# A change to a kernel

A Trainium2 kernel in Tile. Each change is traced through the code before it is run; then its result is given, and at the end why.

## The inputs

From the reference program:

~~~python
kernel_name = 'mk_hybrid_d1_jaxref_r4_de6e15'
~~~

The reference program's inputs, by name, type and shape:

~~~text
L0_attn_a_x: float32 [8, 512, 256]
L0_attn_a_ln1_g: float32 [256]
L0_attn_a_ln1_b: float32 [256]
L0_attn_a_ln2_g: float32 [256]
L0_attn_a_ln2_b: float32 [256]
L0_attn_a_rms_w: float32 [256]
L0_attn_a_in_proj_w: float32 [256, 512]
L0_attn_a_conv_w: float32 [256, 4]
L0_attn_a_conv_b: float32 [256]
L0_attn_a_x_proj_w: float32 [256, 96]
L0_attn_a_dt_proj_w: float32 [64, 256]
L0_attn_a_dt_proj_b: float32 [256]
L0_attn_a_A_log: float32 [256, 16]
L0_attn_a_D_param: float32 [256]
L0_attn_a_out_proj_w: float32 [256, 256]
L0_attn_a_ffn_w1: float32 [256, 1024]
L0_attn_a_ffn_b1: float32 [1024]
L0_attn_a_ffn_w2: float32 [1024, 256]
L0_attn_a_ffn_b2: float32 [256]
L0_attn_b_w_att_val: float32 [16, 16, 16]
L0_attn_b_wv_w: float32 [256, 256]
L0_attn_b_wv_b: float32 [256]
L0_attn_b_out_w: float32 [256, 256]
L0_attn_b_out_b: float32 [256]
L0_ffn_wf: float32 [256, 256]
L0_ffn_uf: float32 [256, 256]
L0_ffn_bf: float32 [256]
L0_ffn_wi: float32 [256, 256]
L0_ffn_ui: float32 [256, 256]
L0_ffn_bi: float32 [256]
L0_ffn_wc: float32 [256, 256]
L0_ffn_uc: float32 [256, 256]
L0_ffn_bc: float32 [256]
L0_ffn_wo: float32 [256, 256]
L0_ffn_uo: float32 [256, 256]
L0_ffn_bo: float32 [256]
L0_ffn_in_c: float32 [256]
~~~

## The kernel

This version passes the check below.

~~~python
from contextlib import ExitStack
import concourse.bass as bass
import concourse.tile as tile
from concourse import mybir
from concourse._compat import with_exitstack
from concourse.bass import ts
from concourse.masks import make_identity
F32 = mybir.dt.float32
AF = mybir.ActivationFunctionType
ALU = mybir.AluOpType
AX = mybir.AxisListType
PSUM = bass.MemoryType.PSUM
P = 128
B = 8
L = 512
E = 256
KC = E // P
TC = L // P
NS = 16
CG = P // NS
UNITS = E // CG
QR = 4
KCONV = 4
R = 64
FF = 4 * E
FC = FF // P
H = 16
DH = E // H
HP = 32
HG = P // HP
G = H // HG
EPS = 1e-5
_VECS = [
    ("rms_w", KC),
    ("conv_b", KC),
    ("dt_b", KC),
    ("D", KC),
    ("g2", KC),
    ("b2", KC),
    ("ffn_b1", FC),
    ("bf", KC),
    ("bi", KC),
    ("bc", KC),
    ("in_c", KC),
    ("conv_w", KC * KCONV),
    ("wv_b", KC),
    ("A_log", UNITS),
]
_ROWS = ["ln1_g", "ln1_b", "ffn_b2"]
_ROWS2 = ["bo", "out_b"]
class Ctx:
    pass
def token_stats(cx, x, name):
    nc = cx.nc
    st = cx.small.tile([P, TC, 6], F32, tag="st", name=f"st_{name}")
    mv = cx.small.tile([P, TC, 2], F32, tag="mv", name=f"mv_{name}")
    for c in range(TC):
        nc.vector.bn_stats(st[:, c, :], x[:, c, :])
    for c in range(TC):
        nc.vector.bn_aggr(mv[:, c, :], st[:, c, :])
    return mv
def inv_sqrt(cx, v, scales, name):
    nc = cx.nc
    n = len(scales)
    ve = cx.small.tile([P, n, TC], F32, tag=f"ve{n}", name=f"ve_{name}")
    r = cx.small.tile([P, n, TC], F32, tag=f"rs{n}", name=f"rs_{name}")
    for i, (scale, eps) in enumerate(scales):
        nc.vector.tensor_scalar(ve[:, i, :], v, scale, eps, ALU.mult, ALU.add)
    nc.gpsimd.tensor_tensor(
        r.rearrange("p n c -> p (n c)"),
        ve.rearrange("p n c -> p (n c)"),
        cx.neg_half[:, : n * TC],
        ALU.pow,
    )
    return r
def layernorm_scales(cx, x, name, scales=((1.0, EPS),)):
    nc = cx.nc
    mv = token_stats(cx, x, name)
    neg = cx.small.tile([P, TC], F32, tag="neg", name=f"neg_{name}")
    nc.vector.tensor_scalar_mul(neg, mv[:, :, 0], -1.0)
    r = inv_sqrt(cx, mv[:, :, 1], scales, name)
    nb = cx.small.tile([P, len(scales), TC], F32, tag=f"nb{len(scales)}", name=f"nb_{name}")
    for i in range(len(scales)):
        nc.gpsimd.tensor_mul(nb[:, i, :], neg, r[:, i, :])
    return [(r[:, i, :], nb[:, i, :]) for i in range(len(scales))]
def normalize(cx, out, x, scales):
    r, nb = scales
    for c in range(TC):
        cx.nc.scalar.activation(
            out[:, c, :], x[:, c, :], AF.Identity, bias=nb[:, c : c + 1], scale=r[:, c : c + 1]
        )
def to_channels(cx, src, k, tag, name, bufs=None):
    ps = cx.psum.tile([P, L], F32, tag=tag, name=name, bufs=bufs)
    for c in range(TC):
        cx.nc.tensor.transpose(ps[:, ts(c, P)], src[:, c, ts(k, P)], cx.ident)
    return ps
def load_a(cx, w):
    nc, pool = cx.nc, cx.wa
    a = Ctx()
    nc.sync.dma_start(cx.X[0], w["x"][0].rearrange("(c p) d -> p c d", p=P))
    a.in_proj = pool.tile([P, KC, 2 * E], F32, name="w_in")
    nc.sync.dma_start(a.in_proj, w["in_proj"].rearrange("(k p) m -> p k m", p=P))
    nc.sync.dma_start(cx.X[1], w["x"][1].rearrange("(c p) d -> p c d", p=P))
    a.x_proj = pool.tile([P, KC, R + 2 * NS], F32, name="w_x")
    nc.sync.dma_start(a.x_proj, w["x_proj"].rearrange("(k p) m -> p k m", p=P))
    a.dt_proj = pool.tile([R, E], F32, name="w_dt")
    nc.sync.dma_start(a.dt_proj, w["dt_proj"])
    a.out_proj = pool.tile([P, KC, E], F32, name="w_op")
    nc.sync.dma_start(a.out_proj, w["out_proj"].rearrange("(k p) m -> p k m", p=P))
    a.w1 = pool.tile([P, KC, FF], F32, name="w_1")
    nc.sync.dma_start(a.w1, w["w1"].rearrange("(k p) m -> p k m", p=P))
    a.w2 = pool.tile([P, FC, E], F32, name="w_2")
    nc.sync.dma_start(a.w2, w["w2"].rearrange("(k p) m -> p k m", p=P))
    for b in (2, 3, 4):
        nc.sync.dma_start(cx.X[b], w["x"][b].rearrange("(c p) d -> p c d", p=P))
    nc.gpsimd.dma_start(cx.gw, w["gates"].rearrange("g (k p) m -> p g k m", p=P))
    a.A = pool.tile([P, UNITS], F32, name="neg_a")
    nc.scalar.activation(a.A, cx.v["A_log"], AF.Exp)
    nc.vector.tensor_scalar_mul(a.A, a.A, -1.0)
    a.sum = pool.tile([P, QR, HP], F32, name="sum")
    nc.gpsimd.memset(a.sum, 0.0)
    for r in range(QR):
        nc.vector.tensor_reduce(
            a.sum[:, r, r * CG : (r + 1) * CG],
            cx.ident.rearrange("p (c s) -> p c s", s=NS),
            AX.X,
            ALU.add,
        )
    return a
def mamba_in(cx, a, t, b):
    nc, v = cx.nc, cx.v
    n = f"a{b}"
    def stats():
        t.x = cx.X[b]
        t.outer, t.inner = layernorm_scales(cx, t.x, n, ((1.0, EPS), (1.0 + EPS, EPS * EPS)))
    def center():
        t.h = cx.tok.tile([P, TC, E], F32, tag="hh", bufs=1, name=f"h_{n}")
        normalize(cx, t.h, t.x, t.inner)
    def affine():
        nc.vector.tensor_mul(t.h, t.h, cx.rows3["ln1_g"])
        nc.vector.tensor_add(t.h, t.h, cx.rows3["ln1_b"])
    def square():
        t.ms = cx.small.tile([P, TC], F32, tag="ms", name=f"ms_{n}")
        sq = cx.ch.tile([P, E], F32, tag="sq", bufs=1, name=f"sq_{n}")
        for c in range(TC):
            nc.scalar.activation(sq, t.h[:, c, :], AF.Square, accum_out=t.ms[:, c : c + 1])
    def rms():
        t.rms = inv_sqrt(cx, t.ms, ((1.0 / E, EPS),), f"{n}_r")
    def outer():
        t.u = cx.tok.tile([P, TC, E], F32, tag="u", bufs=3, name=f"u_{n}")
        normalize(cx, t.u, t.x, t.outer)
    def residual():
        nc.vector.tensor_add(t.u, t.u, t.h)
    def scale():
        for c in range(TC):
            nc.scalar.activation(
                t.h[:, c, :], t.h[:, c, :], AF.Copy, scale=t.rms[:, 0, c : c + 1]
            )
        t.hT = cx.ch.tile([P, KC, L], F32, tag="T", bufs=3, name=f"hT_{n}")
        t.xi = cx.ch.tile([P, KC, KCONV - 1 + L], F32, tag="xi", bufs=1, name=f"xi_{n}")
        t.xc = cx.ch.tile([P, KC, L], F32, tag="xc", name=f"xc_{n}")
        t.zs = cx.ch.tile([P, KC, L], F32, tag="zs", name=f"zs_{n}")
        nc.gpsimd.memset(t.xi[:, :, 0 : KCONV - 1], 0.0)
    def turn(k):
        ps = to_channels(cx, t.h, k, "mm", f"ps_hT_{n}_{k}")
        nc.scalar.activation(t.hT[:, k, :], ps, AF.Copy, scale=v["rms_w"][:, k : k + 1])
    def proj(m):
        ps = cx.psum.tile([P, L], F32, tag="mm", name=f"ps_in_{n}_{m}")
        for k in range(KC):
            nc.tensor.matmul(
                ps, a.in_proj[:, k, ts(m, P)], t.hT[:, k, :], start=(k == 0), stop=(k == KC - 1)
            )
        if m < KC:
            nc.scalar.copy(t.xi[:, m, KCONV - 1 :], ps)
            nc.scalar.activation(
                t.xc[:, m, :],
                ps,
                AF.Identity,
                bias=v["conv_b"][:, m : m + 1],
                scale=v["conv_w"][:, (m + 1) * KCONV - 1 : (m + 1) * KCONV],
            )
        else:
            t.z = getattr(t, "z", []) + [ps]
    def conv(k):
        for j in range(KCONV - 1):
            nc.vector.scalar_tensor_tensor(
                t.xc[:, k, :],
                t.xi[:, k, j : j + L],
                v["conv_w"][:, k * KCONV + j : k * KCONV + j + 1],
                t.xc[:, k, :],
                ALU.mult,
                ALU.add,
            )
    def silu_z():
        for k, ps in enumerate(t.z):
            nc.scalar.activation(t.zs[:, k, :], ps, AF.Silu)
    def silu_x():
        nc.scalar.activation(t.xc, t.xc, AF.Silu)
    def xproj():
        ps = cx.psum.tile([P, L], F32, tag="mm", name=f"ps_x_{n}")
        for k in range(KC):
            nc.tensor.matmul(
                ps[: R + 2 * NS, :],
                a.x_proj[:, k, :],
                t.xc[:, k, :],
                start=(k == 0),
                stop=(k == KC - 1),
            )
        t.dbc = cx.ch.tile([R + 2 * NS, L], F32, tag="dbc", bufs=1, name=f"dbc_{n}")
        nc.scalar.copy(t.dbc, ps[: R + 2 * NS, :])
        t.bc_d = cx.dram.tile([2 * NS, L], F32, tag="bc", name=f"bc_{n}")
        nc.scalar.dma_start(t.bc_d, t.dbc[R : R + 2 * NS, :])
        t.dl = cx.ch.tile([P, KC, L], F32, tag="dl", bufs=1, name=f"dl_{n}")
        t.e = cx.tok.tile([P, KC, L], F32, tag="h", name=f"e_{n}")
    def dt(m):
        ps = cx.psum.tile([P, L], F32, tag="mm", name=f"ps_dt_{n}_{m}")
        nc.tensor.matmul(ps, a.dt_proj[:, ts(m, P)], t.dbc[:R, :], start=True, stop=True)
        bias = v["dt_b"][:, m : m + 1]
        nc.scalar.activation(t.dl[:, m, :], ps, AF.Relu, bias=bias)
        nc.scalar.activation(t.e[:, m, :], ps, AF.Abs, bias=bias)
    def rows():
        t.B = cx.bcast.tile([P, L], F32, tag="B", name=f"B_{n}")
        t.C = cx.bcast.tile([P, L], F32, tag="C", name=f"C_{n}")
        for i, to in enumerate((t.B, t.C)):
            nc.sync.dma_start(
                to, t.bc_d[i * NS : (i + 1) * NS, :].unsqueeze(0).to_broadcast([CG, NS, L])
            )
    def soft_exp():
        t.w = cx.tok.tile([P, KC, L], F32, tag="h", name=f"w_{n}")
        nc.scalar.activation(t.e, t.e, AF.Exp, scale=-1.0)
        nc.scalar.activation(t.w, t.e, AF.Identity, bias=cx.one)
    def soft_rest():
        nc.vector.scalar_tensor_tensor(t.e, t.w, -1.0, t.e, ALU.add, ALU.subtract)
        nc.vector.tensor_sub(t.dl, t.dl, t.e)
    def soft_ln():
        nc.scalar.activation(t.w, t.w, AF.Ln)
    def soft():
        nc.vector.tensor_add(t.dl, t.dl, t.w)
        t.dx = cx.ch.tile([P, KC, L], F32, tag="dx", bufs=1, name=f"dx_{n}")
        nc.vector.tensor_mul(t.dx, t.dl, t.xc)
    def store(what):
        d = cx.dram.tile([KC, P, L], F32, tag=what, name=f"{what}_dram_{n}")
        nc.sync.dma_start(d.rearrange("k p l -> p k l"), getattr(t, what))
        setattr(t, what + "_d", d)
    pieces = {
        f.__name__: f
        for f in (
            stats, center, affine, square, rms, outer, residual, scale, silu_z, silu_x, xproj,
            rows, soft_exp, soft_rest, soft_ln, soft,
        )
    }
    for what in ("dl", "dx"):
        pieces[f"store_{what}"] = lambda what=what: store(what)
    for name, f, count in (("turn", turn, KC), ("proj", proj, 2 * KC), ("conv", conv, KC), ("dt", dt, KC)):
        for i in range(count):
            pieces[f"{name}{i}"] = lambda f=f, i=i: f(i)
    return pieces
def unit_channels(u):
    return u // 16, u % 4, u // 4 % 4
def load_unit(cx, t, b, u, what):
    k, j, r = unit_channels(u)
    pair = getattr(t, what + "_rep")
    if u % 2 == 0:
        pair[u // 2] = cx.rep.tile(
            [P, 2, L], F32, tag=what, bufs=3, name=f"{what}_rep_a{b}_{u}"
        )
    c0 = j * HP + r * CG
    src = getattr(t, what + "_d")[k, c0 : c0 + CG, :]
    cx.nc.sync.dma_start(
        pair[u // 2][:, u % 2, :], src.unsqueeze(1).to_broadcast([CG, NS, L])
    )
def decay(cx, a, t, b, u):
    t.da[u] = cx.psum.tile([P, L], F32, tag="da", bufs=3, name=f"da_a{b}_{u}")
    cx.nc.scalar.activation(
        t.da[u], t.dl_rep[u // 2][:, u % 2, :], AF.Exp, scale=a.A[:, u : u + 1]
    )
def increments(cx, t, b, pair):
    t.bx[pair] = cx.scan.tile([P, 2, L], F32, tag="bx", bufs=2, name=f"bx_a{b}_{pair}")
    cx.nc.gpsimd.tensor_mul(
        t.bx[pair], t.dx_rep[pair], t.B.unsqueeze(1).to_broadcast([P, 2, L])
    )
def scan_pair(cx, t, b, pair):
    units = (2 * pair, 2 * pair + 1)
    hs = {}
    for u in units:
        hs[u] = cx.psum.tile([P, L], F32, tag="hs", name=f"hs_a{b}_{u}")
        cx.nc.vector.tensor_tensor_scan(
            hs[u], t.da[u], t.bx[pair][:, u % 2, :], 0.0, ALU.mult, ALU.add
        )
    for u in units:
        t.hc[u] = cx.scan.tile([P, L], F32, tag="hc", bufs=6, name=f"hc_a{b}_{u}")
        cx.nc.vector.tensor_mul(t.hc[u], hs[u], t.C)
def sum_states(cx, a, t, b, quad):
    k, r = quad // QR, quad % QR
    if r == 0:
        t.y[k] = cx.psum.tile([P, L], F32, tag="y", bufs=1, name=f"y_a{b}_{k}")
    for j in range(4):
        cx.nc.tensor.matmul(
            t.y[k][head(j), :],
            a.sum[:, r, :],
            t.hc[4 * quad + j],
            start=(r == 0),
            stop=(r == QR - 1),
        )
def mamba_out(cx, a, t, b):
    nc, v = cx.nc, cx.v
    n = f"o{b}"
    def gate_out(k):
        nc.vector.scalar_tensor_tensor(
            t.xc[:, k, :], t.xc[:, k, :], v["D"][:, k : k + 1], t.y[k], ALU.mult, ALU.add
        )
        nc.vector.tensor_mul(t.zs[:, k, :], t.zs[:, k, :], t.xc[:, k, :])
    def proj(i):
        c0 = 2 * i
        ps = cx.psum.tile([P, 2, E], F32, tag="mm", name=f"ps_op_{n}_{c0}")
        for i in range(2):
            for k in range(KC):
                nc.tensor.matmul(
                    ps[:, i, :],
                    t.zs[:, k, ts(c0 + i, P)],
                    a.out_proj[:, k, :],
                    start=(k == 0),
                    stop=(k == KC - 1),
                )
        t.proj[c0] = ps
    def add_proj():
        for c0, ps in t.proj.items():
            nc.vector.tensor_add(t.u[:, c0 : c0 + 2, :], t.u[:, c0 : c0 + 2, :], ps)
    def bias():
        nc.gpsimd.tensor_add(t.x, t.x, cx.rows3["ffn_b2"])
    def residual():
        nc.gpsimd.tensor_add(t.x, t.x, t.u)
    def stats():
        t.scales = layernorm_scales(cx, t.u, n)
    def norm():
        t.un = cx.tok.tile([P, TC, E], F32, tag="h", name=f"un_{n}")
        normalize(cx, t.un, t.u, t.scales[0])
        t.h2 = cx.ch.tile([P, KC, L], F32, tag="T", bufs=3, name=f"h2_{n}")
    def turn(k):
        ps = to_channels(cx, t.un, k, "mm", f"ps_h2_{n}_{k}")
        nc.scalar.activation(
            t.h2[:, k, :],
            ps,
            AF.Identity,
            bias=v["b2"][:, k : k + 1],
            scale=v["g2"][:, k : k + 1],
        )
    def up(i):
        half, m0 = i // 4, i % 4 * 2
        if m0 == 0:
            t.f = cx.ch.tile([P, FC, L // 2], F32, tag="f", bufs=1, name=f"f_{n}_{half}")
        ps = cx.psum.tile([P, 2, L // 2], F32, tag="mm", name=f"ps_f_{n}_{i}")
        for m in range(2):
            for k in range(KC):
                nc.tensor.matmul(
                    ps[:, m, :],
                    a.w1[:, k, ts(m0 + m, P)],
                    t.h2[:, k, ts(half, L // 2)],
                    start=(k == 0),
                    stop=(k == KC - 1),
                )
        for m in range(2):
            nc.scalar.activation(
                t.f[:, m0 + m, :],
                ps[:, m, :],
                AF.Relu,
                bias=v["ffn_b1"][:, m0 + m : m0 + m + 1],
            )
    def down(c):
        ps = cx.psum.tile([P, E], F32, tag="mm", name=f"ps_f2_{n}_{c}")
        for m in range(FC):
            nc.tensor.matmul(
                ps,
                t.f[:, m, ts(c % 2, P)],
                a.w2[:, m, :],
                start=(m == 0),
                stop=(m == FC - 1),
            )
        t.down[c] = ps
    def add(c):
        nc.vector.tensor_add(t.x[:, c, :], t.x[:, c, :], t.down[c])
    t.proj, t.down = {}, {}
    pieces = {f.__name__: f for f in (add_proj, bias, residual, stats, norm)}
    for name, f, count in (
        ("gate", gate_out, KC), ("proj", proj, 2), ("turn", turn, KC), ("up", up, 8),
        ("down", down, TC), ("add", add, TC),
    ):
        for i in range(count):
            pieces[f"{name}{i}"] = lambda f=f, i=i: f(i)
    return pieces
GATES = (("f", 0.5), ("i", 0.5), ("g", 1.0))
WO = 3
def first_state(cx, name):
    s = cx.state.tile([P, KC, L], F32, tag="c", name=f"c_{name}_in")
    for k in range(KC):
        cx.nc.vector.tensor_copy(
            s[:, k, :], cx.twice_c[:, k : k + 1].to_broadcast([P, L])
        )
    return s
def gate(cx, n, g, m, xT, s, act, tag):
    nc = cx.nc
    ps = cx.psum.tile([P, L], F32, tag=tag, name=f"ps_{GATES[g][0]}{m}_{n}")
    for at, rhs in ((g, xT), (4 + g, s)):
        for k in range(KC):
            nc.tensor.matmul(
                ps,
                cx.gw[:, at, k, ts(m, P)],
                rhs[:, k, :],
                start=(at == g and k == 0),
                stop=(at != g and k == KC - 1),
            )
    nc.scalar.activation(
        act, ps, AF.Tanh, bias=cx.gate_b[:, g * KC + m : g * KC + m + 1], scale=GATES[g][1]
    )
def recurrent_step(cx, d, b, tok, tok_tag, ch, ch_tag):
    nc = cx.nc
    n = f"{d.name}{b}"
    t = Ctx()
    def stats():
        t.x = cx.X[b]
        t.scales = layernorm_scales(cx, t.x, n)
    def norm():
        t.xn = tok.tile([P, TC, E], F32, tag=tok_tag, name=f"xn_{n}")
        normalize(cx, t.xn, t.x, t.scales[0])
    def turn(k):
        if k == 0:
            t.xT = ch.tile([P, KC, L], F32, tag=ch_tag[0], bufs=ch_tag[1], name=f"xT_{n}")
        ps = to_channels(cx, t.xn, k, cx.fill, f"ps_xT_{n}_{k}")
        nc.scalar.copy(t.xT[:, k, :], ps)
        if k == KC - 1 and d.keep:
            d.xT[b] = cx.xdram.tile([P, KC, L], F32, tag=f"xT{b}", name=f"xT_dram_{n}")
            nc.sync.dma_start(d.xT[b], t.xT)
    def product(g, m):
        if g == 0:
            t.act = [
                cx.tmp.tile([P, L], F32, tag=f"act_{what}", name=f"act_{what}{m}_{n}")
                for what, _ in GATES
            ]
        gate(cx, n, g, m, t.xT, d.s, t.act[g], cx.fill)
    def update(m):
        if m == 0:
            t.s = cx.state.tile([P, KC, L], F32, tag="c", name=f"c_{n}")
        f, i, g = t.act
        for what, by in ((f, d.s[:, m, :]), (i, g)):
            nc.vector.scalar_tensor_tensor(what, what, 1.0, by, ALU.add, ALU.mult)
        nc.vector.scalar_tensor_tensor(t.s[:, m, :], f, 0.5, i, ALU.mult, ALU.add)
        if m == KC - 1:
            d.s = t.s
    def output(i):
        if i == 0:
            t.pre = tok.tile([P, TC, E], F32, tag=tok_tag, name=f"pre_{n}")
        ps = cx.psum.tile([P, 2, E], F32, tag=cx.fill, name=f"ps_o_{n}_{i}")
        for j in range(2):
            for k in range(KC):
                nc.tensor.matmul(
                    ps[:, j, :],
                    t.xT[:, k, ts(2 * i + j, P)],
                    cx.gw[:, WO, k, :],
                    start=(k == 0),
                    stop=(k == KC - 1),
                )
        nc.scalar.copy(t.pre[:, 2 * i : 2 * i + 2, :], ps)
        if i == 1:
            d.pre[b] = cx.xdram.tile([P, TC, E], F32, tag=f"pre{b}", name=f"pre_dram_{n}")
            nc.scalar.dma_start(d.pre[b], t.pre)
    pieces = {f.__name__: f for f in (stats, norm)}
    for name, f, count in (("turn", turn, KC), ("update", update, KC), ("output", output, 2)):
        for i in range(count):
            pieces[f"{name}{i}"] = lambda f=f, i=i: f(i)
    for g in range(3):
        for m in range(KC):
            pieces[f"{GATES[g][0]}{m}"] = lambda g=g, m=m: product(g, m)
    return pieces
def state_output(cx, name, s, tags):
    nc = cx.nc
    cu = cx.out.tile([P, TC, E], F32, name=f"cu_{name}")
    for i in range(2):
        ps_c = cx.psum.tile([P, 2, E], F32, tag=tags[i], name=f"ps_cu_{name}_{i}")
        for j in range(2):
            for k in range(KC):
                nc.tensor.matmul(
                    ps_c[:, j, :],
                    s[:, k, ts(2 * i + j, P)],
                    cx.uo[:, k, :],
                    start=(k == 0),
                    stop=(k == KC - 1),
                )
        nc.vector.tensor_add(
            cu[:, 2 * i : 2 * i + 2, :],
            ps_c,
            cx.rows["bo"].unsqueeze(1).to_broadcast([P, 2, E]),
        )
    return cu
def step_output(cx, n, x, xT, cu):
    nc = cx.nc
    for c0 in range(0, TC, 2):
        ps_o = cx.psum.tile([P, 2, E], F32, tag="gate", name=f"ps_o_{n}_{c0}")
        for i in range(2):
            for k in range(KC):
                nc.tensor.matmul(
                    ps_o[:, i, :],
                    xT[:, k, ts(c0 + i, P)],
                    cx.gw[:, WO, k, :],
                    start=(k == 0),
                    stop=(k == KC - 1),
                )
        th = cx.out.tile([P, 2, E], F32, tag="th", bufs=2, name=f"th_{n}_{c0}")
        nc.vector.tensor_add(th, cu[:, c0 : c0 + 2, :], ps_o)
        nc.scalar.activation(th, th, AF.Tanh)
        nc.vector.tensor_add(x[:, c0 : c0 + 2, :], x[:, c0 : c0 + 2, :], th)
SLOTS = """
| o.gate1 q.g0 i.residual i.rms
| o.proj0 i.scale o.proj1 q.update0
o.add_proj | q.f1 i.turn0 i.turn1 o.stats o.bias
| i.proj0 o.norm i.proj1 o.residual
| o.turn0 o.turn1 i.conv0 q.i1
| o.up0 i.conv1 o.up1 i.proj2 i.proj3 i.silu_z
i.silu_x | o.up2 o.up3
| i.xproj o.down0 e.stats
o.add0 | i.dt0 i.dt1 o.down1 e.center i.soft_exp
o.add1 | c.gate0 o.up4 o.up5 o.up6 i.rows i.soft_rest i.soft_ln
| o.up7 i.soft o.down2 e.affine
o.add2 | q.g1 o.down3 e.outer
o.add3 | q.update1 q.output0 r.stats i.store_dl
| r.norm q.output1 i.store_dx
| r.turn0 r.turn1 r.f0
| r.i0 e.square
""".strip().split("\n")
LAST = """
| o.gate1 q.g0
| o.proj0 o.proj1 q.update0
o.add_proj | q.f1 o.stats o.bias
| o.norm q.i1 o.residual
| o.turn0 o.turn1 o.up0 o.up1
| o.up2 o.up3 o.down0
o.add0 | o.down1 q.g1
o.add1 | o.up4 q.update1 q.output0 o.up5
| o.up6 o.up7 q.output1
| c.gate0 o.down2 o.down3
o.add2 o.add3 | r.stats
| r.norm
| r.turn0 r.turn1 r.f0 r.i0
| r.g0 r.update0
| r.f1 r.i1
| r.g1 r.update1 r.output0 r.output1
""".strip().split("\n")
REST = """
| o.gate1
| o.proj0 o.proj1
o.add_proj | o.stats o.bias
| o.norm o.residual o.turn0 o.turn1
| o.up0 o.up1 o.up2 o.up3 o.down0
o.add0 | o.down1
o.add1 | o.up4 o.up5 o.up6 o.up7
| o.down2
o.add2 | o.down3
o.add3 | r.stats r.norm r.turn0 r.turn1
| r.f0 r.i0 r.g0 r.update0
| r.f1 r.output0 r.i1 r.g1 r.update1
| r.output1
""".strip().split("\n")
def mamba_and_recurrence(cx, a, w, d):
    nc = cx.nc
    T = [Ctx() for _ in range(B)]
    parts = {}
    for b, t in enumerate(T):
        t.da, t.hc, t.bx, t.dl_rep, t.dx_rep, t.y = {}, {}, {}, {}, {}, {}
        i = mamba_in(cx, a, t, b)
        o = mamba_out(cx, a, t, b)
        r = recurrent_step(cx, d, b, cx.tok, "h", cx.ch, ("T", 3))
        for who, ahead, pieces in (
            ("e", 2, i), ("i", 1, i), ("c", 0, o), ("o", -1, o), ("r", -1, r), ("q", -2, r),
        ):
            parts[who, b - ahead] = pieces
    def run(b, names):
        for one in names.split():
            who, what = one.split(".")
            if (who, b) in parts:
                parts[who, b][what]()
    run(
        -1,
        "i.stats e.stats i.center i.affine i.square i.outer i.rms i.residual i.scale i.turn0 i.turn1 "
        "i.proj0 i.proj1 i.conv0 i.conv1 e.center e.outer i.proj2 i.proj3 i.silu_z i.silu_x i.xproj "
        "e.affine i.dt0 i.dt1 i.rows i.soft_exp i.soft_rest i.soft_ln i.soft i.store_dl i.store_dx "
        "e.square",
    )
    for u in range(6):
        for what in ("dl", "dx"):
            load_unit(cx, T[0], 0, u, what)
    increments(cx, T[0], 0, 0)
    for u in range(3):
        decay(cx, a, T[0], 0, u)
    for b in range(B + 1):
        t = T[b] if b < B else None
        after = T[b + 1] if b + 1 < B else None
        for slot, text in enumerate(REST if b == B else LAST if b == B - 1 else SLOTS):
            early, late = text.split("|")
            late = late.split()
            def sums():
                if slot % 2 == 0 and t and slot > 0:
                    sum_states(cx, a, t, b, slot // 2 - 1)
                elif slot == 0 and b > 0:
                    sum_states(cx, a, T[b - 1], b - 1, 7)
            if slot in (0, 8):
                sums()
            run(b, early)
            if t:
                pair = slot + 1
                if pair < 16:
                    increments(cx, t, b, pair)
                elif after:
                    increments(cx, after, b + 1, 0)
                scan_pair(cx, t, b, slot)
            for i in range(2):
                u = 2 * slot + 3 + i
                if t and u < UNITS:
                    decay(cx, a, t, b, u)
                elif t and after:
                    decay(cx, a, after, b + 1, u - UNITS)
                half = (len(late) + 1) // 2
                run(b, " ".join(late[half:] if i else late[:half]))
                if i == 0 and slot not in (0, 8):
                    sums()
            if t:
                for what in ("dl", "dx"):
                    for u in (2 * slot + 6, 2 * slot + 7):
                        if u < UNITS:
                            load_unit(cx, t, b, u, what)
                        elif after:
                            load_unit(cx, after, b + 1, u - UNITS, what)
            if b == 0 and slot == 4:
                nc.vector.tensor_scalar_mul(cx.gw[:, 4:], cx.gw[:, 4:], 0.5)
            if slot == 15 and 2 <= b <= 4:
                old = b - 1
                cx.spilled[old] = cx.xdram.tile([P, TC, E], F32, tag=f"x{old}", name=f"x_dram_{old}")
                nc.sync.dma_start(cx.spilled[old], cx.X[old])
            if slot == 2 and 3 <= b <= 5:
                cx.X[b + 2] = cx.X[b - 2]
                nc.sync.dma_start(
                    cx.X[b + 2], w["x"][b + 2].rearrange("(c p) d -> p c d", p=P)
                )
def head(j):
    return slice(j * HP, (j + 1) * HP)
def load_attention(cx, w, pool):
    nc = cx.nc
    rows = pool.tile([P, len(_ROWS2), E], F32, name="rows2")
    nc.gpsimd.dma_start(rows, w["rows2"].partition_broadcast(P))
    for i, name in enumerate(_ROWS2):
        cx.rows[name] = rows[:, i, :]
        cx.rows3[name] = rows[:, i : i + 1, :].to_broadcast([P, TC, E])
    cx.uo = pool.tile([P, KC, E], F32, name="uo")
    nc.gpsimd.dma_start(cx.uo, w["uo"].rearrange("(k p) m -> p k m", p=P))
    nc.gpsimd.tensor_scalar_mul(cx.uo, cx.uo, 0.5)
    cx.watt = pool.tile([P, KC, P], F32, name="watt")
    nc.gpsimd.dma_start(cx.watt, w["watt"].rearrange("k p m -> p k m"))
    cx.wv = pool.tile([P, KC, E], F32, name="wv")
    nc.gpsimd.dma_start(cx.wv, w["wv"].rearrange("(k p) m -> p k m", p=P))
    cx.ow = pool.tile([P, KC, E], F32, name="ow")
    nc.gpsimd.dma_start(cx.ow, w["ow"].rearrange("(k p) m -> p k m", p=P))
def fixed_tiles(cx):
    nc = cx.nc
    c = Ctx()
    c.va, c.keys = [], []
    for what in ("mp", "va0", "va1"):
        t = cx.fixed.tile([P, TC, H, HP], F32, name=what)
        nc.gpsimd.memset(t, 0.0)
        if what == "mp":
            c.mp = t
        else:
            nc.gpsimd.memset(t[:, :, :, DH:], 1.0)
            c.va.append(t)
    mark = cx.fixed.tile([P, 1], F32, name="mark")
    nc.vector.tensor_reduce(
        mark, cx.ident.rearrange("p (j r) -> p r j", r=HP)[:, DH, :], AX.X, ALU.add
    )
    for i in range(2):
        t = cx.fixed.tile([P, G, L], F32, name=f"keys{i}")
        for g in range(G):
            nc.gpsimd.tensor_copy(t[:, g, :], mark.to_broadcast([P, L]))
        c.keys.append(t)
    return c
def output_bias(cx, c):
    nc = cx.nc
    cx.out_b = cx.fixed.tile([P, 1, E], F32, name="out_bias")
    wide = cx.fixed.tile([P, KC, P], F32, name="wv_b_wide")
    ps = cx.psum.tile([P, E], F32, tag=cx.fill, name="ps_out_bias")
    for k in range(KC):
        nc.gpsimd.tensor_copy(wide[:, k, :], cx.v["wv_b"][:, k : k + 1].to_broadcast([P, P]))
        nc.tensor.matmul(ps, wide[:, k, :], cx.ow[:, k, :], start=(k == 0), stop=(k == KC - 1))
    nc.vector.tensor_add(cx.out_b[:, 0, :], cx.rows["out_b"], ps)
def attention_in(cx, c, b, other=None):
    nc = cx.nc
    n = f"c{b}"
    x = cx.X[b]
    keys, va = c.keys[b % 2], c.va[b % 2]
    t = Ctx()
    def bank(i):
        return other if other and i else cx.fill
    def stats():
        t.mv = token_stats(cx, x, n)
        t.r = inv_sqrt(cx, t.mv[:, :, 1], ((1.0, EPS),), n)
    def norm():
        t.xn = cx.att.tile([P, TC, E], F32, tag="xc", bufs=1, name=f"xn_{n}")
        for i in range(TC):
            nc.vector.tensor_scalar(
                t.xn[:, i, :],
                x[:, i, :],
                t.mv[:, i, 0:1],
                t.r[:, 0, i : i + 1],
                ALU.subtract,
                ALU.mult,
            )
        nc.gpsimd.tensor_add(x, x, cx.out_b.to_broadcast([P, TC, E]))
        t.xT = cx.att.tile([P, KC, L], F32, tag="xT", bufs=1, name=f"xT_{n}")
        t.q = cx.att.tile([P, G, L], F32, tag="q", name=f"q_{n}")
        c.made[b] = keys, t.q
    def turn(k):
        ps = to_channels(cx, t.xn, k, bank(k), f"ps_xT_{n}_{k}", bufs=1)
        nc.scalar.copy(t.xT[:, k, :], ps)
        for i in range(2 * HG):
            nc.sync.dma_start(
                keys[i % HG * HP : i % HG * HP + DH, 2 * k + i // HG, :],
                t.xT[i * DH : (i + 1) * DH, k, :],
            )
    def queries(k):
        ps = cx.psum.tile([P, 2, L], F32, tag="two", bufs=3, name=f"ps_q_{n}_{k}")
        for i in range(2):
            half = slice(i * P // 2, (i + 1) * P // 2)
            nc.tensor.matmul(
                ps[:, i, :], cx.watt[half, k, :], t.xT[half, k, :], start=True, stop=True
            )
        nc.scalar.mul(t.q[:, 2 * k : 2 * k + 2, :], ps, DH**-0.5)
    def vals(i):
        ps = cx.psum.tile([P, 2, E], F32, tag=bank(i), bufs=1, name=f"ps_v_{n}_{i}")
        for j in range(2):
            for k in range(KC):
                nc.tensor.matmul(
                    ps[:, j, :],
                    t.xT[:, k, ts(2 * i + j, P)],
                    cx.wv[:, k, :],
                    start=(k == 0),
                    stop=(k == KC - 1),
                )
        nc.scalar.copy(
            va[:, 2 * i : 2 * i + 2, :, 0:DH], ps.rearrange("p c (h d) -> p c h d", d=DH)
        )
    pieces = {"stats": stats, "norm": norm}
    for i in range(2):
        pieces[f"turn{i}"] = lambda i=i: turn(i)
        pieces[f"queries{i}"] = lambda i=i: queries(i)
        pieces[f"vals{i}"] = lambda i=i: vals(i)
    return pieces
def scores(cx, name, lhs, rhs):
    pair = []
    for j0 in range(0, HG, 2):
        ps = cx.psum.tile([P, 2, L], F32, tag="two", bufs=3, name=f"{name}_{j0}")
        for i in range(2):
            rows = head(j0 + i)
            cx.nc.tensor.matmul(ps[:, i, :], lhs[rows, :], rhs[rows, :], start=True, stop=True)
        pair.append(ps)
    return pair
def row_max(cx, c, b, made, g, t):
    keys, q = made
    pair = scores(cx, f"ps_s_c{b}_{g}_{t}", q[:, g, ts(t, P)], keys[:, g, :])
    for i, ps in enumerate(pair):
        h = g * HG + 2 * i
        cx.nc.vector.tensor_reduce(
            c.mp[:, t, h : h + 2, DH], ps, AX.X, ALU.max, negate=True
        )
def take_max(cx, c, b, made, g):
    nc = cx.nc
    _, q = made
    ps = cx.psum.tile([P, L], F32, tag=cx.fill, name=f"ps_m_c{b}_{g}")
    for t in range(TC):
        nc.tensor.transpose(
            ps[:, ts(t, P)],
            c.mp[:, t, g * HG : (g + 1) * HG, :].rearrange("p h d -> p (h d)"),
            cx.ident,
        )
    nc.vector.tensor_add(q[:, g, :], q[:, g, :], ps)
def attend(cx, b, made, g, t):
    keys, q = made
    pair = scores(cx, f"ps_e_c{b}_{g}_{t}", keys[:, g, ts(t, P)], q[:, g, :])
    es = []
    for i, ps in enumerate(pair):
        e = cx.att.tile([P, 2, L], F32, tag="e", bufs=4, name=f"e_c{b}_{g}_{t}_{i}")
        cx.nc.scalar.activation(e, ps, AF.Exp)
        es.append(e)
    return es
def values(cx, c, b, g, t, es, po):
    for j in range(HG):
        cx.nc.tensor.matmul(
            po[head(j), :],
            c.va[b % 2][:, t, g * HG + j, :],
            es[j // 2][:, j % 2, :],
            start=(t == 0),
            stop=(t == TC - 1),
        )
def collect(cx, c, b, g, po):
    nc = cx.nc
    if g == 0:
        c.o[b] = cx.att.tile([P, KC, L], F32, tag="o", name=f"o_c{b}")
        c.sum[b] = cx.att.tile([P, KC, L], F32, tag="sum", name=f"sum_c{b}")
    oT = cx.att.tile([P, L], F32, tag="oT", name=f"oT_c{b}_{g}")
    nc.scalar.copy(oT, po)
    for i, to in enumerate((c.o[b], c.sum[b])):
        for j in range(HG):
            at = (g % 2 * HG + j) * DH
            row = j * HP + i * DH
            nc.sync.dma_start(to[at : at + DH, g // 2, :], oT[row : row + DH, :])
def attention_out(cx, c, b):
    nc = cx.nc
    n = f"c{b}"
    x = cx.X[b]
    def divide(k, half):
        part = ts(half, L // 2)
        s = c.sum[b][:, k, part]
        nc.vector.reciprocal(s, s)
        o = c.o[b][:, k, part]
        nc.vector.tensor_mul(o, o, s)
    def project(c0):
        ps = cx.psum.tile([P, 2, E], F32, tag=cx.fill, name=f"ps_w_{n}_{c0}")
        for i in range(2):
            for k in range(KC):
                nc.tensor.matmul(
                    ps[:, i, :],
                    c.o[b][:, k, ts(c0 + i, P)],
                    cx.ow[:, k, :],
                    start=(k == 0),
                    stop=(k == KC - 1),
                )
        nc.vector.tensor_add(x[:, c0 : c0 + 2, :], x[:, c0 : c0 + 2, :], ps)
    pieces = {}
    for half in range(2):
        for k in range(KC):
            pieces[f"divide{k}{half}"] = lambda k=k, half=half: divide(k, half)
        pieces[f"project{half}"] = lambda half=half: project(2 * half)
    return pieces
GAPS = """
n.stats:d.turn0 d.turn1 d.f0 n.norm d.i0 n.turn0 o.divide10:n.turn1 max
d.g0 o.divide11:d.update0 n.queries0 o.project0 n.queries1 d.f1 o.project1 max
d.i1 p.load:c.divide00 d.g1 p.add:c.divide01 n.vals0 d.update1 n.vals1 max
. . . e.stats . e.norm . max
""".split()
def late_output(cx, cu, d, b):
    nc = cx.nc
    t = Ctx()
    def load():
        t.pre = cx.att.tile([P, TC, E], F32, tag="pre", bufs=1, name=f"pre_back_{b}")
        nc.sync.dma_start(t.pre, d.pre[b])
    def add(part=slice(0, TC)):
        pre, x = t.pre[:, part, :], cx.X[b][:, part, :]
        nc.vector.tensor_add(pre, pre, cu[:, part, :])
        nc.scalar.activation(pre, pre, AF.Tanh)
        nc.vector.tensor_add(x, x, pre)
    return {
        "load": load,
        "add": add,
        "add0": lambda: add(slice(0, TC // 2)),
        "add1": lambda: add(slice(TC // 2, TC)),
    }
def attention(cx, c, d, d_b, cu):
    steps = [(b, g) for b in range(B) for g in range(G)]
    c.made, c.o, c.sum, behind = {}, {}, {}, None
    late = [late_output(cx, cu, d_b, b) for b in range(B)]
    first = attention_in(cx, c, 0, other="po")
    late[0]["load"]()
    late[0]["add0"]()
    late[0]["add1"]()
    late[1]["load"]()
    for what in "stats norm turn0 turn1 queries0 vals0 queries1 vals1".split():
        first[what]()
    for t in range(TC):
        row_max(cx, c, 0, c.made[0], 0, t)
    take_max(cx, c, 0, c.made[0], 0)
    late[1]["add"]()
    parts = {
        ("d", b): recurrent_step(cx, d, b, cx.att, "xn", cx.att, ("xnT", 2))
        for b in range(B)
    }
    for b in range(2, B):
        parts["p", b - 2] = late[b]
    for b in range(B):
        parts["n", b - 1] = attention_in(cx, c, b)
        parts["c", b] = parts["o", b + 1] = attention_out(cx, c, b)
    for b in range(B):
        parts["e", b - 1] = parts["d", b]
    def fill(b, g, at):
        for one in GAPS[at].replace(":", " ").split():
            if one == ".":
                continue
            if one == "max":
                if (b, g) != steps[-1]:
                    b1, g1 = steps[steps.index((b, g)) + 1]
                    take_max(cx, c, b1, c.made[b1], g1)
                continue
            who, what = one.split(".")
            key = (who, b - 2 if who in "de" else b)
            if key in parts:
                parts[key][what]()
    def catch_up():
        b, g, t, es, po = behind
        values(cx, c, b, g, t, es, po)
        if t == TC - 1:
            collect(cx, c, b, g, po)
    for at, (b, g) in enumerate(steps):
        po = None
        for t in range(TC):
            if at + 1 < len(steps):
                b1, g1 = steps[at + 1]
                row_max(cx, c, b1, c.made[b1], g1, t)
            fill(b, g, 2 * (g * TC + t))
            if behind is not None:
                catch_up()
            es = attend(cx, b, c.made[b], g, t)
            fill(b, g, 2 * (g * TC + t) + 1)
            if po is None:
                po = cx.psum.tile([P, L], F32, tag="po", bufs=1, name=f"ps_o_c{b}_{g}")
            behind = (b, g, t, es, po)
    catch_up()
    return parts
def stage_d_rest(cx, d, parts, out):
    for what in "divide10 project0 divide11 project1".split():
        parts["o", B][what]()
    for b in (B - 2, B - 1):
        for what in "stats norm turn0 turn1 f0 i0 g0 update0 f1 i1 g1 update1".split():
            if not (b == B - 2 and what in ("stats", "norm")):
                parts["d", b][what]()
    cu = state_output(cx, "d", d.s, ("gate", "gate"))
    for b in range(B):
        xT = cx.keep.tile([P, KC, L], F32, tag="xTd", name=f"xT_back_{b}")
        cx.nc.sync.dma_start(xT, d.xT[b])
        step_output(cx, f"d{b}", cx.X[b], xT, cu)
        cx.nc.sync.dma_start(out[b].rearrange("(c p) d -> p c d", p=P), cx.X[b])
@with_exitstack
def hybrid_kernel(ctx: ExitStack, tc: tile.TileContext, w, out):
    nc = tc.nc
    cx = Ctx()
    cx.nc = nc
    const = ctx.enter_context(tc.tile_pool(name="const", bufs=1))
    cx.small = ctx.enter_context(tc.tile_pool(name="small", bufs=4))
    cx.X = [const.tile([P, TC, E], F32, name=f"x{b}") for b in range(5)] + [None] * 3
    cx.spilled = {}
    cx.ident = const.tile([P, P], F32, name="ident")
    make_identity(nc, cx.ident)
    cx.one = const.tile([P, 1], F32, name="one")
    nc.gpsimd.memset(cx.one, 1.0)
    cx.neg_half = const.tile([P, 2 * TC], F32, name="neg_half")
    nc.gpsimd.memset(cx.neg_half, -0.5)
    nv = sum(c for _, c in _VECS)
    vecs = const.tile([P, nv], F32, name="vecs")
    nc.scalar.dma_start(vecs, w["vecs"])
    cx.v, at = {}, 0
    for name, cols in _VECS:
        cx.v[name] = vecs[:, at : at + cols]
        at += cols
    rows = const.tile([P, len(_ROWS), E], F32, name="rows")
    nc.scalar.dma_start(rows, w["rows"].partition_broadcast(P))
    cx.rows = {name: rows[:, i, :] for i, name in enumerate(_ROWS)}
    cx.rows3 = {
        name: rows[:, i : i + 1, :].to_broadcast([P, TC, E]) for i, name in enumerate(_ROWS)
    }
    cx.gw = const.tile([P, 7, KC, E], F32, name="gw")
    cx.gate_b = const.tile([P, 3 * KC], F32, name="gate_b")
    cx.twice_c = const.tile([P, KC], F32, name="twice_c")
    for g, (name, half) in enumerate((("bf", 0.5), ("bi", 0.5), ("bc", 1.0))):
        nc.vector.tensor_scalar_mul(cx.gate_b[:, g * KC : (g + 1) * KC], cx.v[name], half)
    nc.vector.tensor_scalar_mul(cx.twice_c, cx.v["in_c"], 2.0)
    def pool(stack, name, bufs, **kw):
        return stack.enter_context(tc.tile_pool(name=name, bufs=bufs, **kw))
    engines = {
        mybir.EngineType.PE,
        mybir.EngineType.DVE,
        mybir.EngineType.Activation,
        mybir.EngineType.Pool,
        mybir.EngineType.SP,
    }
    cx.xdram = pool(ctx, "x_dram", 1, space=bass.MemoryType.DRAM)
    cx.state = pool(ctx, "state", 2)
    cx.tmp = pool(ctx, "tmp", 1)
    d_b = Ctx()
    d_b.name, d_b.keep, d_b.pre, d_b.xT = "b", False, {}, {}
    with ExitStack() as st:
        cx.wa = pool(st, "a_w", 1)
        cx.dram = pool(st, "a_dram", 2, space=bass.MemoryType.DRAM)
        cx.tok = pool(st, "a_tok", 2)
        cx.ch = pool(st, "a_ch", 2)
        cx.bcast = pool(st, "a_bcast", 2)
        cx.rep = pool(st, "a_rep", 2)
        cx.scan = pool(st, "a_scan", 2)
        cx.psum = pool(st, "a_psum", 2, space=PSUM)
        cx.fill = "mm"
        a = load_a(cx, w)
        d_b.s = first_state(cx, "b")
        with tc.manual_schedule(engines=engines):
            mamba_and_recurrence(cx, a, w, d_b)
    load_attention(cx, w, pool(ctx, "c_w", 1))
    back = pool(ctx, "x_back", 1)
    for b, was in cx.spilled.items():
        cx.X[b] = back.tile([P, TC, E], F32, name=f"x_back{b}")
        nc.sync.dma_start(cx.X[b], was)
    d = Ctx()
    d.name, d.keep, d.xT, d.pre = "d", True, {}, {}
    with ExitStack() as st:
        cx.att = pool(st, "c_att", 2)
        with ExitStack() as st2:
            cx.fixed = pool(st2, "c_fixed", 1)
            cx.out = pool(st2, "c_out", 1)
            c = fixed_tiles(cx)
            cx.psum = pool(st2, "c_psum", 1, space=PSUM)
            cx.fill = "one"
            output_bias(cx, c)
            cu = state_output(cx, "b", d_b.s, ("one", "po"))
            d.s = first_state(cx, "d")
            with tc.manual_schedule(engines=engines - {mybir.EngineType.Pool, mybir.EngineType.SP}):
                parts = attention(cx, c, d, d_b, cu)
        cx.keep = pool(st, "d_keep", 6)
        cx.out = pool(st, "d_out", 1)
        cx.psum = pool(st, "d_psum", 8, space=PSUM)
        cx.fill = "gate"
        stage_d_rest(cx, d, parts, out)
def lay_out(i):
    import numpy as np
    i = {k: np.asarray(v) for k, v in i.items()}
    A, F, T = "L0_attn_a_", "L0_ffn_", "L0_attn_b_"
    def cols(a):
        a = a.reshape(-1, P, *a.shape[1:])
        return np.moveaxis(a, 1, 0).reshape(P, -1)
    vec = {
        "rms_w": A + "rms_w",
        "conv_b": A + "conv_b",
        "dt_b": A + "dt_proj_b",
        "D": A + "D_param",
        "g2": A + "ln2_g",
        "b2": A + "ln2_b",
        "ffn_b1": A + "ffn_b1",
        "bf": F + "bf",
        "bi": F + "bi",
        "bc": F + "bc",
        "in_c": F + "in_c",
        "conv_w": A + "conv_w",
        "wv_b": T + "wv_b",
    }
    row = {
        "ln1_g": A + "ln1_g",
        "ln1_b": A + "ln1_b",
        "ffn_b2": A + "ffn_b2",
    }
    row2 = {
        "bo": F + "bo",
        "out_b": T + "out_b",
    }
    watt = np.zeros((KC, P, P), np.float32)
    for h in range(H):
        r = h % (2 * HG) * DH
        m = h % HG * HP
        watt[h // (2 * HG), r : r + DH, m : m + DH] = i[T + "w_att_val"][h]
    a_log = i[A + "A_log"].reshape(KC, 4, QR, CG, NS).transpose(3, 4, 0, 2, 1).reshape(P, UNITS)
    vecs = [a_log if name == "A_log" else cols(i[vec[name]]) for name, _ in _VECS]
    return {
        "x": i[A + "x"],
        "vecs": np.concatenate(vecs, axis=1),
        "rows": np.stack([i[row[name]] for name in _ROWS]),
        "rows2": np.stack([i[row2[name]] for name in _ROWS2]),
        "in_proj": i[A + "in_proj_w"],
        "x_proj": i[A + "x_proj_w"],
        "dt_proj": i[A + "dt_proj_w"],
        "out_proj": i[A + "out_proj_w"],
        "w1": i[A + "ffn_w1"],
        "w2": i[A + "ffn_w2"],
        "gates": np.stack([i[F + k].T for k in ("wf", "wi", "wc", "wo", "uf", "ui", "uc")]),
        "uo": i[F + "uo"].T,
        "watt": watt,
        "wv": i[T + "wv_w"].T,
        "ow": i[T + "out_w"].T,
    }
def kernel(**inputs):
    import numpy as _np
    import concourse.bacc as _bacc
    import concourse.tile as _tile
    from concourse import mybir as _mybir
    from concourse.bass_utils import run_bass_kernel_spmd as _run
    nc = _bacc.Bacc("TRN2", target_bir_lowering=False, num_devices=1)
    arrays, aps = {}, {}
    for name, a in lay_out(inputs).items():
        a = _np.ascontiguousarray(a)
        arrays[f"in_{name}_dram"] = a
        aps[name] = nc.dram_tensor(
            f"in_{name}_dram", a.shape, _mybir.dt.from_np(a.dtype), kind="ExternalInput"
        ).ap()
    out = nc.dram_tensor("out_0_dram", (B, L, E), F32, kind="ExternalOutput").ap()
    with _tile.TileContext(nc) as tc:
        hybrid_kernel(tc, aps, out)
    r = _run(nc, [arrays], core_ids=[0])
    return r.results[0]["out_0_dram"]
~~~

## The check

Each version is built for the chip and then run in the instruction-level simulator with its race detector on. The run must end, and the outputs must be finite and agree with the reference within bounds. A version can fail by a data race, a semaphore race, a deadlock, NaN or inf, wrong values, a read of memory that it has not written, or a refusal by the build. The simulator fills memory that was never written with NaN and refuses most reads of bytes that still belong to an earlier tile. Tile gives a tile its slot at its first write; tiles of one tag take their slots in the order in which the code first writes them, while other ready work may be reordered; a deadlock over slots is found when the kernel is built.

## Change 1, to the kernel above

~~~diff
--- before.py
+++ after.py
@@ -837,10 +837,10 @@
         pieces[f"project{half}"] = lambda half=half: project(2 * half)
     return pieces
 GAPS = """
-n.stats:d.turn0 d.turn1 d.f0 n.norm d.i0 n.turn0 o.divide10:n.turn1 max
-d.g0 o.divide11:d.update0 n.queries0 o.project0 n.queries1 d.f1 o.project1 max
-d.i1 p.load:c.divide00 d.g1 p.add:c.divide01 n.vals0 d.update1 n.vals1 max
-. . . e.stats . e.norm . max
+d.turn0 d.turn1 n.stats:d.f0 . n.norm p.load d.i0 max
+n.turn0 n.turn1 o.divide10:d.g0 . o.divide11:n.queries0 n.queries1 d.update0:o.project0 max
+p.sum:d.f1 p.tanh o.project1 n.vals0 c.divide00:d.i1 p.add . max
+c.divide01:d.g1 . n.vals1 . d.update1:e.stats . e.norm max
 """.split()
 def late_output(cx, cu, d, b):
     nc = cx.nc
@@ -848,32 +848,35 @@
     def load():
         t.pre = cx.att.tile([P, TC, E], F32, tag="pre", bufs=1, name=f"pre_back_{b}")
         nc.sync.dma_start(t.pre, d.pre[b])
+    def sum(part=slice(0, TC)):
+        pre = t.pre[:, part, :]
+        nc.vector.tensor_add(pre, pre, cu[:, part, :])
+    def tanh(part=slice(0, TC)):
+        nc.scalar.activation(t.pre[:, part, :], t.pre[:, part, :], AF.Tanh)
     def add(part=slice(0, TC)):
-        pre, x = t.pre[:, part, :], cx.X[b][:, part, :]
-        nc.vector.tensor_add(pre, pre, cu[:, part, :])
-        nc.scalar.activation(pre, pre, AF.Tanh)
-        nc.vector.tensor_add(x, x, pre)
-    return {
-        "load": load,
-        "add": add,
-        "add0": lambda: add(slice(0, TC // 2)),
-        "add1": lambda: add(slice(TC // 2, TC)),
-    }
+        x = cx.X[b][:, part, :]
+        nc.vector.tensor_add(x, x, t.pre[:, part, :])
+    pieces = {f.__name__: f for f in (load, sum, tanh, add)}
+    for half in range(2):
+        part = slice(half * TC // 2, (half + 1) * TC // 2)
+        for f in (sum, tanh, add):
+            pieces[f"{f.__name__}{half}"] = lambda f=f, part=part: f(part)
+    return pieces
 def attention(cx, c, d, d_b, cu):
     steps = [(b, g) for b in range(B) for g in range(G)]
     c.made, c.o, c.sum, behind = {}, {}, {}, None
     late = [late_output(cx, cu, d_b, b) for b in range(B)]
     first = attention_in(cx, c, 0, other="po")
-    late[0]["load"]()
-    late[0]["add0"]()
-    late[0]["add1"]()
+    for what in "load sum0 tanh0 sum1 tanh1 add0 add1".split():
+        late[0][what]()
     late[1]["load"]()
     for what in "stats norm turn0 turn1 queries0 vals0 queries1 vals1".split():
         first[what]()
     for t in range(TC):
         row_max(cx, c, 0, c.made[0], 0, t)
     take_max(cx, c, 0, c.made[0], 0)
-    late[1]["add"]()
+    for what in "sum tanh add".split():
+        late[1][what]()
     parts = {
         ("d", b): recurrent_step(cx, d, b, cx.att, "xn", cx.att, ("xnT", 2))
         for b in range(B)
~~~

### Trace

1. The diff, hunk by hunk.
   - `GAPS` is rewritten. It still holds four lines of colon- and dot-separated pieces. It moves when pieces touch PSUM tag `one`, tag `two`, the att tags `xc`, `xT`, `q`, `xn`, `xnT`, `pre`, the tmp tags `act_*`, the state tag `c`, `keys`, `va`, `c.o`, `c.sum` and `cx.X`.
   - `late_output` splits the old `add` into `sum`, `tanh` and `add`, with half variants; it touches tag `pre` (bufs=1), `cu` and `cx.X[b]`.
   - `attention` calls the split pieces for `late[0]` and `late[1]` before the loop.

2. Number of entries. `fill` indexes `GAPS[at]` with `2 * (g * TC + t)` and that plus 1, so 0 to 31. The new first line splits into `d.turn0`, `d.turn1`, `n.stats:d.f0`, `.`, `n.norm`, `p.load`, `d.i0`, `max`: 8. The second runs `n.turn0` to `max`: 8. The third, with `p.sum:d.f1`, `p.tanh`, `o.project1`, `n.vals0`, `c.divide00:d.i1`, `p.add`, `.`, `max`: 8. The fourth: `c.divide01:d.g1`, `.`, `n.vals1`, `.`, `d.update1:e.stats`, `.`, `e.norm`, `max`: 8. The total is 32, and `max` stays at 7, 15, 23, 31.

3. Names. Is any old piece lost? The n pieces (stats 2, norm 4, turns 8 and 9, queries 12 and 13, vals 19 and 26) are all there. The d pieces are turns 0 and 1, f0 2, i0 6, g0 10, update0 14, f1 16, i1 20, g1 24, update1 28. The o pieces are divide10 10, divide11 12, project0 14, project1 18. The c pieces are 20 and 24, the p pieces load 5, sum 16, tanh 17, add 21, and the e pieces 28 and 30. None is missing. `def sum` shadows the builtin only inside `late_output`, which makes no builtin call to it; the `sum(c for _, c in _VECS)` is in another function. The dictionary takes keys load, sum, tanh, add from `f.__name__`, and the lambda binds `f=f, part=part`. Slices are 0:2 and 2:4.

4. The `pre` tile, one slot. Before the loop: load 0, sum0, tanh0, sum1, tanh1, add0, add1, then load 1, so the second load follows every reader of the first in code order. Then `late[1]` runs sum, tanh, add. At b=0, index 5 loads `late[2]`, summed at 16, tanh at 17, added at 21. At b=1, load of `late[3]` comes after that add. At b=5 `late[7]` is last; for b=6 the key `("p", 6)` is absent. Each slot wait points to earlier instructions, so no cycle. Operands remain SBUF on VectorE and ScalarE, with the same arithmetic: pre+cu, Tanh, x+pre.

5. Is `X` complete before it is normalized? At b the pieces n work on b+1 and p on b+2. `late[2].add` is at b=0 index 21, and `n.stats` for 2 is at b=1 index 2. `late[1]` is finished before the loop, ahead of `n.stats` for 1 at b=0. This closes.

6. Attention inputs of b+1. `norm` at 4 sets `c.made[b+1]` and writes `xn`; turns at 8 and 9 write `xT` and issue the key DMAs. Queries at 12 and 13 read `xT` and fill `q`. The first consumer is `row_max` at step (b,3), t=0, which precedes index 24. Keys and q are all written by then. Do the key writes hit buffers in use? `keys[(b+1) % 2]` was last read by `attend` of b-1 at (b-1,3,3), earlier. `xT` has bufs=1; its last reader is vals1 at 26 and the next first write is turn0 at index 8 of the following b. `xc` is read by the turns at 8 and 9 and rewritten at index 4 of the next b. `q` has two slots, and b-1 is finished.

7. Values. vals0 at 19 and vals1 at 26 write `va[(b+1) % 2]`, shared with b-1. The last `values` for b-1 is the `catch_up` in (b,0,t=0), between indices 0 and 1. The first reader for b+1 is at (b+1,0,t=1). Both vals are in between, so the moved vals1 closes as well.

8. Divide before collect? `collect(b,1)` runs in the `catch_up` of (b,2,t=0), after index 16 and before 17. `c.divide00` needs k=0, that is g 0 and 1, and sits at 20; `c.divide01` at 24. `collect(b,3)` runs at (b+1,0,t=0), and divide10 is at index 10 of b+1, divide11 at 12. `project0` at 14 reads half 0 for both k: divide00 in the previous b and divide10 now. `project1` at 18 reads half 1: divide01 and divide11, both earlier. The allocation of `c.o[b+1]` at (b+1,1) takes the second slot; `c.o[b+2]` waits for project1 of b, issued at (b+1,2).

9. Recurrence. At b, e is d[b-1] and d is d[b-2]. e.stats at 28 reads `X[b-1]`, whose project1 ran at 18 of the same b. For b=1 the key `("e", -1)` gives d[0], right. d.turn0 at index 0 of b+1 reads `xn` written at 30. `act_f` for m=1 is first written at 16, after `update0` at 14 read it; `f0` of the next batch is at 2, after `update1` at 28. `f1`, `i1` and `g1` read the old `d.s`, replaced only at 28. State slots are two: old and new. The third state waits for readers that all precede it.

10. PSUM. `two` is 3 slots of 2 banks, `one` and `po` one bank each: 8. Does `one` cycle? Users: turns, gates, `take_max`, project, vals. Each writes with matmuls and is evacuated by ScalarE or VectorE inside the same piece, before the next piece allocates. Queries take one `two` slot and release it through `nc.scalar.mul` in the same piece. With PE, ACT and DVE kept in code order, every wait is on earlier code. The Trainium skill states that engines touching one bank and quadrant at once collide; Tile serialises same-bank pairs of two engines within a tile, and the slot release orders successive tiles.

11. Small pool, 4 slots. At most n.stats and e.stats tiles are alive, two generations; `mv` and `rs1` of n are read by norm at 4, and those of e at 30. GpSimd's `pow` reads SBUF only and is unchanged. Could `nb1` on Pool be rotated early? No: the slot release orders the next tile after its readers.

12. Tail. After b=7, d[6] has had stats and norm (e key 5) and the rest of d up to 5 is done, which matches `stage_d_rest`, where 6 skips stats and norm. `parts["o", 8]` does divide10, project0, divide11, project1; divide00 and divide01 of 7 ran at 20 and 24. The order there is that project0 needs half 0 only. No mismatch.

13. Weighing. No fault was met. The riskiest moved access is `c.divide00` and `c.divide01` against the collect DMAs and the projections, closed by `collect` at (b,2,0) before index 20 and by projections at 14 and 18 of the next b. Next is the single `pre` slot, closed by p.add at 21 before the next p.load at 5. The forecast is that the version passes.

Verdict before the run: it passes the check (chance of passing: 95 in 100).

### Result

The version passed the check. It also gave the right result on a Trainium2 chip.

## Why change 1 passed

A near version read memory that it had not written, or went out of bounds:

~~~text
RuntimeError: Attempt to read data for sbuf tensor sum_c0_6342 (id: 1103) accessed memory that's potentially conflicting with
  - zs_a6_3748 (line 162, id: 695)
  - xc_a7_4477 (line 161, id: 823)
~~~

From that version to this one:

~~~diff
--- before.py
+++ after.py
@@ -838,8 +838,8 @@
     return pieces
 GAPS = """
-d.turn0 d.turn1 n.stats:d.f0 . n.norm . d.i0 max
+d.turn0 d.turn1 n.stats:d.f0 . n.norm p.load d.i0 max
 n.turn0 n.turn1 o.divide10:d.g0 . o.divide11:n.queries0 n.queries1 d.update0:o.project0 max
-c.divide00:d.f1 . o.project1 n.vals0 c.divide01:d.i1 p.load . max
-p.sum:d.g1 p.tanh p.add:n.vals1 . d.update1:e.stats . e.norm max
+p.sum:d.f1 p.tanh o.project1 n.vals0 c.divide00:d.i1 p.add . max
+c.divide01:d.g1 . n.vals1 . d.update1:e.stats . e.norm max
 """.split()
 def late_output(cx, cu, d, b):
~~~

The easiest place to break was `c.divide00`, which takes `nc.vector.reciprocal(s, s)` over all 128 partitions of `c.sum[b][:, 0, :]`, first half. Those rows come from two collects: `at = (g % 2 * HG + j) * DH` puts g=0 in partitions 0 to 63 and g=1 in 64 to 127.

`catch_up` runs one tile behind, so `collect(b, 1)` is issued in the first tile of g=2, after `fill` index 16 and before 17. This version has `c.divide00:d.i1` at index 20 and `c.divide01:d.g1` at 24, both later in the code.

The near version had `c.divide00:d.f1` at index 16. There the divide was traced before `collect(b, 1)`, so no dependency on those DMAs could exist, and rows 64 to 127 had not been written under that tile. At b=0 those bytes still belonged to stage-a tiles: the message names `sum_c0_6342` against `zs_a6_3748` and `xc_a7_4477`. The code decides the order: a read is tied only to writes traced before it. Moving that entry past index 16 is what removes this read. Moving `p.load` is not part of that message.

The trace in hindsight. Step 8 decided it: it set `collect(b,1)` "after index 16 and before 17" and the divides at 20 and 24, the boundary the near version crossed. Step 11 has a false detail: it says mv and rs1 "of n are read by norm at 4, and those of e at 30". The recurrent `norm` reads `rs1` and `nb1`; its `mv` is used only inside `stats`. The finding is unaffected. The other steps recount correctly. The pass settles, for the simulator and for this run on the chip, the doubts on the single `pre` slot, the state slots and the `one` bank order. No step rested on left-out lines.

To carry over. When a hand-written schedule moves a consumer, place it against the call that traces its last producer, including work deferred by one trip and its position between the two fills of that trip.
